# A change to a kernel

A Trainium2 kernel in Tile for eight cores. Each change is traced through the code before it is run; then its result is given, and at the end why.

## The inputs

From the reference program:

~~~python
kernel_name = 'mk_adj_preln_d2_adj_r2_f7a256'
~~~

The reference program's inputs, by name, type and shape, before any split over the cores:

~~~text
x: bfloat16 [4096, 512]
adj: bfloat16 [4096, 4096]
L0_gnn_key: bfloat16 [4096, 512]
L0_gnn_value: bfloat16 [4096, 512]
L0_gnn_Wq: bfloat16 [512, 512]
L0_gnn_bq: bfloat16 [512]
L0_gnn_Wk: bfloat16 [512, 512]
L0_gnn_bk: bfloat16 [512]
L0_gnn_Wv: bfloat16 [512, 512]
L0_gnn_bv: bfloat16 [512]
L0_gnn_Wm: bfloat16 [512, 512]
L0_gnn_bm: bfloat16 [512]
L1_gnn_weight: bfloat16 [512, 512]
L1_gnn_bias: bfloat16 [512]
~~~

## The kernel

This version passes the check below.

~~~python
from contextlib import ExitStack
import concourse.bass as bass
import concourse.tile as tile
from concourse import mybir
from concourse.masks import make_identity
BF = mybir.dt.bfloat16
F32 = mybir.dt.float32
U32 = mybir.dt.uint32
U16 = mybir.dt.uint16
ALU = mybir.AluOpType
ACT = mybir.ActivationFunctionType
GROUPS = [list(range(8))]
DOWN = 1e-9
S0 = DOWN / 64.0
THR = 1e-5 * DOWN
def input_shard_spec():
    cores = ("core_a", "core_b", "hbm")
    return {"L0_gnn_Wm": (cores, None)}
def kernel(tc, ins, outs):
    nc = tc.nc
    x_d, adj_d = ins["x"], ins["adj"]
    out_d = outs[0]
    pid = nc.partition_id()
    def rows(ap):
        return ap.rearrange("(q r j) d -> q r j d", q=4, r=16, j=64)
    with (
        tc.tile_pool(name="const", bufs=1) as const,
        tc.tile_pool(name="big", bufs=1) as big,
        tc.psum_pool(name="psA", bufs=4) as psA,
        tc.psum_pool(name="psV", bufs=2) as psV,
        tc.psum_pool(name="psT", bufs=2) as psT,
        ExitStack() as ctx,
    ):
        ctx.enter_context(tc.manual_schedule(engines={mybir.EngineType.PE, mybir.EngineType.SP}))
        keyT = [big.tile([128, 8, 512], BF, name=f"keyT{q}", offset=q * 8192) for q in range(4)]
        val = [big.tile([128, 8, 2, 512], BF, name=f"val{h}", offset=32768 + h * 16384) for h in range(2)]
        warm = const.tile([128, 512], BF, name="lb")
        nc.vector.memset(warm[:], 0.0)
        ident = const.tile([128, 128], BF, name="ident")
        make_identity(nc, ident[:])
        ones = const.tile([1, 128], BF, name="ones")
        nc.gpsimd.memset(ones[:], 1.0)
        mhalf = const.tile([128, 4], F32, name="mhalf")
        nc.gpsimd.memset(mhalf[:], -0.5)
        qkT = const.tile([128, 4, 512], BF, name="qkT")
        xb = const.tile([128, 4, 512], BF, name="xb")
        wl = const.tile([128, 4, 512], BF, name="wl")
        W2g = const.tile([128, 8, 320], BF, name="W2g")
        brow = const.tile([1, 1024], BF, name="brow")
        c_s = const.tile([128, 4], F32, name="c_s")
        bqk_s = const.tile([128, 4], F32, name="bqk_s")
        def mm(ps, lhsT, rhs, start, stop):
            nc.tensor.matmul(ps, lhsT, rhs, start=start, stop=stop)
        evac_n = [0]
        def evac(out, in_):
            evac_n[0] += 1
            if evac_n[0] % 2:
                nc.scalar.copy(out, in_)
            else:
                nc.vector.tensor_copy(out, in_)
        def transposes(src):
            ps = psT.tile([128, 512], BF, name="tp")
            for a in range(4):
                nc.tensor.transpose(ps[:, a * 128 : a * 128 + 128], src[:, a * 128 : a * 128 + 128], ident[:])
            return ps
        work = ctx.enter_context(tc.tile_pool(name="work", bufs=2))
        av = rows(adj_d)
        def load_adj(t):
            rr, par = divmod(t, 2)
            a = work.tile([128, 4096], BF, name="adj", bufs=3)
            if t == 1:
                nc.gpsimd.tensor_copy(a[0:1, 0:2], kTl[3][0:1, 0:2])
            for q in range(4):
                nc.sync.dma_start(
                    a[q * 32 : q * 32 + 32, :],
                    av[q, bass.ds(pid * 2 + rr, 1), :, :].rearrange("r (j u) m -> j u (r m)", u=2)[:, par, :],
                )
            return a
        def load_val(engine, h):
            v = rows(ins["L0_gnn_value"])
            for q in range(4):
                engine.dma_start(
                    val[h][q * 32 : q * 32 + 32, :, :, :].rearrange("p r u d -> p r (u d)"),
                    v[q, 8 * h : 8 * h + 8, :, :].rearrange("r (j u) d -> j r (u d)", u=2),
                )
        with tc.tile_pool(name="head", bufs=1) as hp:
            with tc.collective(replica_groups=GROUPS, shared_outs=[k[:] for k in keyT] + [W2g[:]], sems=5) as cc:
                kt = hp.tile([128, 1, 4, 512], BF, name="kt")
                nc.sync.dma_start(
                    kt[:], ins["L0_gnn_key"].rearrange("(q i k) d -> k i q d", q=4, i=8)[:, bass.ds(pid, 1), :, :]
                )
                wq = hp.tile([128, 4, 512], BF, name="wq")
                wk = hp.tile([128, 4, 512], BF, name="wk")
                wv = hp.tile([128, 4, 512], BF, name="wv")
                wm = hp.tile([64, 512], BF, name="wm")
                for w_, n in ((wq, "L0_gnn_Wq"), (wk, "L0_gnn_Wk"), (wv, "L0_gnn_Wv")):
                    nc.scalar.dma_start(w_[:], ins[n].rearrange("(p k) d -> p k d", p=128))
                vecs = hp.tile([128, 3, 4], BF, name="vecs")
                for n, b in enumerate(["L0_gnn_bq", "L0_gnn_bk", "L0_gnn_bv"]):
                    nc.gpsimd.dma_start(vecs[:, n, :], ins[b].rearrange("(p k) -> p k", p=128))
                nc.gpsimd.dma_start(brow[:, 0:512], ins["L0_gnn_bm"].rearrange("(a p) -> a p", a=1))
                nc.gpsimd.dma_start(brow[:, 512:1024], ins["L1_gnn_bias"].rearrange("(a p) -> a p", a=1))
                xv = rows(x_d)
                for q in range(4):
                    nc.sync.dma_start(
                        xb[q * 32 : q * 32 + 32, :, :].rearrange("p (r u) d -> p r (u d)", u=2),
                        xv[q, bass.ds(pid * 2, 2), :, :].rearrange("r (j u) d -> j r (u d)", u=2),
                    )
                nc.sync.dma_start(wm[:], ins["L0_gnn_Wm"][:, :])
                adjs = [load_adj(0)]
                def bcast(sem, dst, src):
                    inc = cc.remote_dma_broadcast_einops(dst, src, remote_sem=cc.sems[sem], repeat="R p f -> S p R f")
                    cc.wait_inc(cc.sems[sem], inc, acquire=[dst])
                ps = psA.tile([128, 512], F32, name="sc")
                for k in range(8):
                    mm(ps[:], warm[:, 0:128], warm[:], True, True)
                kTl = []
                for q in range(4):
                    ps = transposes(kt[:, 0, q, :])
                    k_ = hp.tile([128, 512], BF, name=f"kTl{q}")
                    evac(k_[:], ps[:])
                    bcast(q, keyT[q][:], k_[:])
                    kTl.append(k_)
                st = hp.tile([128, 4, 6], F32, name="st")
                mv = hp.tile([128, 4, 2], F32, name="mv")
                for t in range(4):
                    nc.vector.bn_stats(st[:, t, :], xb[:, t, :])
                for t in range(4):
                    nc.vector.bn_aggr(mv[:, t, :], st[:, t, :])
                ve = hp.tile([128, 4], F32, name="ve")
                nc.vector.tensor_scalar(ve[:], mv[:, :, 1], 1e-5, None, ALU.add)
                rs = hp.tile([128, 4], F32, name="rs")
                nc.gpsimd.tensor_tensor(rs[:], ve[:], mhalf[:], ALU.pow)
                nm = hp.tile([128, 4], F32, name="nm")
                nc.vector.scalar_tensor_tensor(nm[:], mv[:, :, 0], -1.0, rs[:], ALU.mult, ALU.mult)
                h = []
                for t in range(4):
                    h_ = hp.tile([128, 512], BF, name=f"h{t}")
                    if t % 2:
                        nc.scalar.activation(h_[:], xb[:, t, :], ACT.Relu, bias=nm[:, t : t + 1], scale=rs[:, t : t + 1])
                    else:
                        nc.vector.tensor_scalar(
                            h_[:], xb[:, t, :], rs[:, t : t + 1], nm[:, t : t + 1], ALU.mult, ALU.add
                        )
                    h.append(h_)
                M = hp.tile([128, 4, 512], BF, name="M")
                for a in range(4):
                    ps = psA.tile([128, 512], F32, name="sc")
                    for k in range(4):
                        mm(ps[:], wq[:, k, a * 128 : a * 128 + 128], wk[:, k, :], k == 0, k == 3)
                    evac(M[:, a, :], ps[:])
                u_b = hp.tile([128, 4], BF, name="u_b")
                psu = psV.tile([128, 512], F32, name="pv")
                for g, w_ in ((0, wk), (1, wq)):
                    for a in range(4):
                        for k in range(4):
                            mm(
                                psu[:, g * 4 + a : g * 4 + a + 1],
                                w_[:, k, a * 128 : a * 128 + 128],
                                vecs[:, g, k : k + 1],
                                k == 0,
                                k == 3,
                            )
                nc.vector.tensor_scalar(bqk_s[:], psu[:, 0:4], S0, None, ALU.mult)
                nc.vector.tensor_copy(u_b[:], psu[:, 4:8])
                bB = hp.tile([128, 4, 128], BF, name="bB")
                nc.vector.tensor_copy(bB[:], vecs[:, 0, :].unsqueeze(2).to_broadcast([128, 4, 128]))
                hT = hp.tile([128, 4, 512], BF, name="hT")
                for t in range(4):
                    ps = transposes(h[t][:])
                    dst = hT[:, :, t * 128 : t * 128 + 128]
                    src = ps[:].rearrange("p (a n) -> p a n", a=4)
                    if t % 2:
                        nc.scalar.activation(dst, src, ACT.Relu)
                    else:
                        nc.vector.tensor_scalar(dst, src, 0.0, None, ALU.max)
                wmT = hp.tile([128, 4, 64], BF, name="wmT")
                ps = psT.tile([128, 512], BF, name="tp")
                for k in range(4):
                    nc.tensor.transpose(
                        ps[:, k * 64 : k * 64 + 64], wm[:].rearrange("o (p k) -> o p k", k=4)[:, :, k], ident[0:64, 0:64]
                    )
                nc.vector.tensor_copy(wmT[:], ps[:, 0:256].rearrange("p (k o) -> p k o", k=4))
                for kb in range(4):
                    ps = psA.tile([128, 512], F32, name="sc")
                    for a in range(4):
                        mm(ps[:], M[:, a, kb * 128 : kb * 128 + 128], hT[:, a, :], a == 0, a == 3)
                    if kb % 2:
                        nc.vector.tensor_scalar(qkT[:, kb, :], ps[:], S0, bqk_s[:, kb : kb + 1], ALU.mult, ALU.add)
                    else:
                        nc.scalar.activation(qkT[:, kb, :], ps[:], ACT.Identity, bias=bqk_s[:, kb : kb + 1], scale=S0)
                psc = psV.tile([128, 512], F32, name="pv")
                for t in range(4):
                    for a in range(4):
                        mm(psc[:, t : t + 1], hT[:, a, t * 128 : t * 128 + 128], u_b[:, a : a + 1], a == 0, False)
                    for k in range(4):
                        mm(psc[:, t : t + 1], bB[:, k, :], vecs[:, 1, k : k + 1], False, k == 3)
                nc.vector.tensor_scalar(c_s[:], psc[:, 0:4], S0, None, ALU.mult)
                w2l = hp.tile([128, 320], BF, name="w2l")
                nc.gpsimd.memset(w2l[:, 256:320], 0.0)
                ps = psV.tile([128, 512], F32, name="pv")
                for a in range(4):
                    for k in range(4):
                        mm(ps[:, a * 64 : a * 64 + 64], wv[:, k, a * 128 : a * 128 + 128], wmT[:, k, :], k == 0, k == 3)
                for k in range(4):
                    mm(ps[0:1, 256:320], vecs[:, 2, k : k + 1], wmT[:, k, :], k == 0, k == 3)
                nc.vector.tensor_copy(w2l[:, 0:256], ps[:, 0:256])
                nc.vector.tensor_copy(w2l[0:1, 256:320], ps[0:1, 256:320])
                bcast(4, W2g[:], w2l[:])
                adjs.append(load_adj(1))
                nc.gpsimd.tensor_copy(val[0][0:1, 0, 0, 0:2], kTl[3][0:1, 0:2])
                load_val(nc.gpsimd, 0)
                adjs.append(load_adj(2))
        mid = ctx.enter_context(tc.tile_pool(name="mid", bufs=1, reuse_waits="tile"))
        PTs = [mid.tile([128, 4, 1024], BF, name=f"PT{t}") for t in range(2)]
        SUP = [mid.tile([128, 8, 512], BF, name=f"sup{t}") for t in range(2)]
        adjT = [mid.tile([128, 16, 4, 64], BF, name=f"adjT{t}") for t in range(2)]
        lb = warm
        def load_adjq(t):
            rr, par = divmod(t, 2)
            a = work.tile([128, 4, 1024], BF, name="adj", bufs=3)
            for q in range(4):
                nc.sync.dma_start(
                    a[q * 32 : q * 32 + 32, :, :],
                    av[:, bass.ds(pid * 2 + rr, 1), :, q * 1024 : q * 1024 + 1024].rearrange(
                        "b r (j u) m -> j u b (r m)", u=2
                    )[:, par],
                )
            return a
        def transpose_adj(a, dst):
            d = dst[:].rearrange("p r b f -> p r (b f)").bitcast(U32).rearrange("p r (b n) -> p r b n", b=4)
            for bn in range(4):
                nc.vector.transpose(d[:, :, bn, :], a[:, bn, :].bitcast(U32).rearrange("p (r j) -> p r j", r=16))
        chains = []
        def tick():
            for c in list(chains):
                c[0] -= 1
                if c[0] == 0:
                    try:
                        c[0] = next(c[1])
                    except StopIteration:
                        chains.remove(c)
        mx, w = {}, {}
        def scores(t, q):
            a = adjs[t]
            if q == 0:
                mx[t] = work.tile([128, 4], F32, name="mx")
                w[t] = []
            t1 = work.tile([128, 1024], BF, name="t1")
            for c in range(2):
                ps = psA.tile([128, 512], F32, name="sc")
                for kb in range(4):
                    mm(
                        ps[:],
                        qkT[:, kb, t * 128 : t * 128 + 128],
                        keyT[q][:, 4 * c : 4 * c + 4, kb * 128 : kb * 128 + 128],
                        kb == 0,
                        kb == 3,
                    )
                nc.scalar.activation(t1[:, c * 512 : c * 512 + 512], ps[:], ACT.Identity, bias=c_s[:, t : t + 1])
            w_ = work.tile([128, 1024], BF, name="w", bufs=6)
            nc.vector.tensor_tensor(w_[:], t1[:], a[:, q * 1024 : q * 1024 + 1024], ALU.mult)
            mk = work.tile([128, 1024], BF, name="mk")
            if q % 2:
                nc.scalar.activation(mk[:], w_[:], ACT.Abs)
            else:
                nc.vector.tensor_scalar(mk[:].bitcast(U16), w_[:].bitcast(U16), 0x7FFF, None, ALU.bitwise_and)
            nc.vector.tensor_scalar(mk[:], mk[:], THR, None, ALU.is_lt)
            nc.vector.tensor_tensor_reduce(
                w_[:], w_[:], mk[:], 1.0 / DOWN, -3.0e38, ALU.subtract, ALU.max, mx[t][:, q : q + 1]
            )
            w[t].append(w_)
        def softmax(t):
            nmx = work.tile([128, 1], F32, name="nmx")
            nc.vector.tensor_reduce(nmx[:], mx[t][:], mybir.AxisListType.X, ALU.max, negate=True)
            ds = work.tile([128, 4], F32, name="ds")
            PT = PTs[t % 2]
            for q in range(4):
                nc.scalar.activation(w[t][q][:], w[t][q][:], ACT.Exp, bias=nmx[:], accum_out=ds[:, q : q + 1])
                tp = work.tile([128, 512], U32, name="tpq", bufs=3)
                nc.vector.transpose(
                    tp[:].rearrange("p (n r) -> p r n", r=16), w[t][q][:].bitcast(U32).rearrange("p (r j) -> p r j", r=16)
                )
                for bn in range(4):
                    nc.sync.dma_start(PT[q * 32 : q * 32 + 32, bn, :].bitcast(U32), tp[bn * 32 : bn * 32 + 32, :])
            return PT, ds
        pv_ps = {}
        def attend(t, PT, k):
            if k == 0:
                pv_ps[t] = psV.tile([128, 512], F32, name="pv")
            P4 = PT[:].rearrange("p b (n r u) -> p (b n) r u", r=16, u=2)
            for i in range(8 * k, 8 * k + 8):
                r, u = divmod(i, 2)
                mm(pv_ps[t][:], P4[:, :, r, u], val[r // 8][:, r % 8, u, :], i == 0, i == 31)
        def chain(t, ds, cc, sem, dst):
            den = work.tile([128, 1], F32, name="den")
            nc.vector.tensor_reduce(den[:], ds[:], mybir.AxisListType.X, ALU.add)
            rden = work.tile([128, 1], F32, name="rden")
            nc.vector.reciprocal(rden[:], den[:])
            o = work.tile([128, 512], BF, name="o", bufs=1)
            nc.scalar.activation(o[:], pv_ps[t][:], ACT.Copy, scale=rden[:])
            yield 1
            pt = transposes(o[:])
            oT = work.tile([128, 512], BF, name="oT", bufs=1)
            nc.scalar.copy(oT[:], pt[:])
            yield 1
            ps = psV.tile([128, 512], F32, name="pv")
            for a in range(4):
                mm(ps[:], oT[:, a * 128 : a * 128 + 128], W2g[:, :, a * 64 : a * 64 + 64], a == 0, a == 3)
            x1 = work.tile([128, 512], F32, name="x1", bufs=1)
            nc.vector.tensor_tensor(x1[:], ps[:], xb[:, t, :], ALU.add)
            st = work.tile([128, 6], F32, name="ln_st")
            nc.vector.bn_stats(st[:], x1[:])
            mv = work.tile([128, 2], F32, name="ln_mv")
            nc.vector.bn_aggr(mv[:], st[:])
            ve = work.tile([128, 1], F32, name="ln_ve")
            nc.vector.tensor_scalar(ve[:], mv[:, 1:2], 1e-5, None, ALU.add)
            rs = work.tile([128, 1], F32, name="ln_rs")
            nc.gpsimd.tensor_tensor(rs[:], ve[:], mhalf[:, 0:1], ALU.pow)
            nm = work.tile([128, 1], F32, name="ln_nm")
            nc.vector.scalar_tensor_tensor(nm[:], mv[:, 0:1], -1.0, rs[:], ALU.mult, ALU.mult)
            h2 = work.tile([128, 512], BF, name="h2", bufs=1)
            nc.scalar.activation(h2[:], x1[:], ACT.Relu, bias=nm[:], scale=rs[:])
            yield 2
            pt = transposes(h2[:])
            h2T = work.tile([128, 512], BF, name="h2T", bufs=1)
            nc.scalar.copy(h2T[:], pt[:])
            yield 1
            ps2 = psV.tile([128, 512], F32, name="pv")
            for a in range(4):
                mm(ps2[:], h2T[:, a * 128 : a * 128 + 128], wl[:, a, :], a == 0, a == 3)
            sl = work.tile([128, 512], BF, name="supl")
            nc.scalar.copy(sl[:], ps2[:])
            inc = cc.remote_dma_broadcast_einops(dst[:], sl[:], remote_sem=sem, repeat="R p f -> S p R f")
            cc.wait_inc(sem, inc, acquire=[dst[:]])
            nc.gpsimd.tensor_tensor(xb[:, t, :], x1[:], lb[:], ALU.add)
        def start_chain(*args):
            c = chain(*args)
            chains.append([next(c), c])
        def gather(t, n, first, last):
            rr, u = divmod(t, 2)
            v = adjT[n][:].rearrange("p r b (n u) -> p r (b n) u", u=2)
            for R in range(8):
                mm(acc[n][:], v[:, 2 * R + rr, :, u], SUP[t][:, R, :], first and R == 0, last and R == 7)
        with tc.collective(replica_groups=GROUPS, shared_outs=[SUP[0][:], SUP[1][:]], sems=2) as cc:
            for q in range(4):
                scores(0, q)
            s0 = softmax(0)
            load_val(nc.sync, 1)
            for q in range(4):
                scores(1, q)
                if q == 2:
                    bb = work.tile([128, 512], BF, name="bb", bufs=1)
                    ps = psV.tile([128, 512], F32, name="pv")
                    mm(ps[:], ones[:], W2g[0:1, :, 256:320], True, False)
                    mm(ps[:], ones[:], brow[:, 0:512], False, True)
                    nc.scalar.copy(bb[:], ps[:])
                    ps = psV.tile([128, 512], F32, name="pv")
                    mm(ps[:], ones[:], brow[:, 512:1024], True, True)
                    nc.scalar.copy(lb[:], ps[:])
                    for t in range(4):
                        nc.gpsimd.tensor_tensor(xb[:, t, :], xb[:, t, :], bb[:], ALU.add)
            aq0 = load_adjq(0)
            nc.sync.dma_start(wl[:], ins["L1_gnn_weight"].rearrange("(k p) d -> p k d", p=128))
            s1 = softmax(1)
            adjs.append(load_adj(3))
            scores(2, 0)
            scores(2, 1)
            attend(0, s0[0], 0)
            scores(2, 2)
            attend(0, s0[0], 1)
            scores(2, 3)
            attend(0, s0[0], 2)
            attend(0, s0[0], 3)
            s2 = softmax(2)
            aq1 = load_adjq(1)
            transpose_adj(aq0, adjT[0])
            start_chain(0, s0[1], cc, cc.sems[0], SUP[0])
            for q in range(4):
                scores(3, q)
                tick()
                attend(1, s1[0], q)
                tick()
            s3 = softmax(3)
            transpose_adj(aq1, adjT[1])
            start_chain(1, s1[1], cc, cc.sems[1], SUP[1])
            for k in range(4):
                attend(2, s2[0], k)
                tick()
            acc = [psA.tile([128, 512], F32, name="sc") for _ in range(4)]
            gather(0, 0, True, False)
            tick()
            assert not chains
        for t in (2, 3):
            SUP.append(big.tile([128, 8, 512], BF, name=f"sup{t}", offset=(t - 2) * 8192))
            adjT.append(big.tile([128, 16, 4, 64], BF, name=f"adjT{t}", offset=t * 8192))
        for t in (2, 3):
            transpose_adj(load_adjq(t), adjT[t])
        FIN = [big.tile([128, 8, 512], BF, name=f"fin{n}", offset=32768 + n * 8192) for n in range(4)]
        with tc.collective(replica_groups=GROUPS, shared_outs=[SUP[2][:], SUP[3][:]], sems=2) as cc:
            start_chain(2, s2[1], cc, cc.sems[0], SUP[2])
            for k in range(4):
                attend(3, s3[0], k)
                tick()
            start_chain(3, s3[1], cc, cc.sems[1], SUP[3])
            for t in range(2):
                for n in range(4):
                    if t or n:
                        gather(t, n, t == 0, False)
                        tick()
            assert not chains
        ov = rows(out_d)
        with tc.collective(replica_groups=GROUPS, shared_outs=[f[:] for f in FIN], sems=4) as cc:
            for n in range(4):
                gather(2, n, False, False)
            for n in range(4):
                gather(3, n, False, True)
                nc.vector.tensor_tensor(xb[:, n, :], acc[n][:], xb[:, n, :], ALU.add)
                inc = cc.remote_dma_broadcast_einops(
                    FIN[n][:], xb[:, n, :], remote_sem=cc.sems[n], repeat="R p f -> S p R f"
                )
                cc.wait_inc(cc.sems[n], inc, acquire=[FIN[n][:]])
                rr, par = divmod(n, 2)
                on = ov.rearrange("q (R r) (j u) d -> r u q j R d", r=2, u=2)[rr, par]
                for q in range(4):
                    nc.sync.dma_start(on[q], FIN[n][q * 32 : q * 32 + 32, :, :])
~~~

## The check

Each version is built for the chip and then run in the instruction-level simulator with its race detector on. The run must end, and the outputs must be finite and agree with the reference within bounds. A version can fail by a data race, a semaphore race, a deadlock, NaN or inf, wrong values, a read of memory that it has not written, or a refusal by the build. The simulator fills memory that was never written with NaN and refuses most reads of bytes that still belong to an earlier tile. Tile gives a tile its slot at its first write; tiles of one tag take their slots in the order in which the code first writes them, while other ready work may be reordered; a deadlock over slots is found when the kernel is built.

## Change 1, to the kernel above

~~~diff
--- before.py
+++ after.py
@@ -9,6 +9,7 @@
 U16 = mybir.dt.uint16
 ALU = mybir.AluOpType
 ACT = mybir.ActivationFunctionType
+E = mybir.EngineType
 GROUPS = [list(range(8))]
 DOWN = 1e-9
 S0 = DOWN / 64.0
@@ -31,7 +32,7 @@
         tc.psum_pool(name="psT", bufs=2) as psT,
         ExitStack() as ctx,
     ):
-        ctx.enter_context(tc.manual_schedule(engines={mybir.EngineType.PE, mybir.EngineType.SP}))
+        ctx.enter_context(tc.manual_schedule(engines={E.PE, E.SP, E.Activation, E.DVE, E.Pool}))
         keyT = [big.tile([128, 8, 512], BF, name=f"keyT{q}", offset=q * 8192) for q in range(4)]
         val = [big.tile([128, 8, 2, 512], BF, name=f"val{h}", offset=32768 + h * 16384) for h in range(2)]
         warm = const.tile([128, 512], BF, name="lb")
@@ -68,8 +69,6 @@
         def load_adj(t):
             rr, par = divmod(t, 2)
             a = work.tile([128, 4096], BF, name="adj", bufs=3)
-            if t == 1:
-                nc.gpsimd.tensor_copy(a[0:1, 0:2], kTl[3][0:1, 0:2])
             for q in range(4):
                 nc.sync.dma_start(
                     a[q * 32 : q * 32 + 32, :],
@@ -83,134 +82,120 @@
                     val[h][q * 32 : q * 32 + 32, :, :, :].rearrange("p r u d -> p r (u d)"),
                     v[q, 8 * h : 8 * h + 8, :, :].rearrange("r (j u) d -> j r (u d)", u=2),
                 )
+        wm = const.tile([64, 512], BF, name="wm")
+        wmT = const.tile([128, 4, 64], BF, name="wmT")
+        w2l = const.tile([128, 320], BF, name="w2l")
+        wv = wl
+        vecs = const.tile([128, 3, 4], BF, name="vecs")
         with tc.tile_pool(name="head", bufs=1) as hp:
-            with tc.collective(replica_groups=GROUPS, shared_outs=[k[:] for k in keyT] + [W2g[:]], sems=5) as cc:
-                kt = hp.tile([128, 1, 4, 512], BF, name="kt")
+            cc = ctx.enter_context(ExitStack())
+            ccA = cc.enter_context(
+                tc.collective(replica_groups=GROUPS, shared_outs=[k[:] for k in keyT] + [W2g[:]], sems=5)
+            )
+            def bcast(sem, dst, src):
+                inc = ccA.remote_dma_broadcast_einops(dst, src, remote_sem=ccA.sems[sem], repeat="R p f -> S p R f")
+                ccA.wait_inc(ccA.sems[sem], inc, acquire=[dst])
+            wq = hp.tile([128, 4, 512], BF, name="wq")
+            wk = hp.tile([128, 4, 512], BF, name="wk")
+            nc.scalar.dma_start(wq[:], ins["L0_gnn_Wq"].rearrange("(p k) d -> p k d", p=128))
+            xv = rows(x_d)
+            for q in range(4):
                 nc.sync.dma_start(
-                    kt[:], ins["L0_gnn_key"].rearrange("(q i k) d -> k i q d", q=4, i=8)[:, bass.ds(pid, 1), :, :]
-                )
-                wq = hp.tile([128, 4, 512], BF, name="wq")
-                wk = hp.tile([128, 4, 512], BF, name="wk")
-                wv = hp.tile([128, 4, 512], BF, name="wv")
-                wm = hp.tile([64, 512], BF, name="wm")
-                for w_, n in ((wq, "L0_gnn_Wq"), (wk, "L0_gnn_Wk"), (wv, "L0_gnn_Wv")):
-                    nc.scalar.dma_start(w_[:], ins[n].rearrange("(p k) d -> p k d", p=128))
-                vecs = hp.tile([128, 3, 4], BF, name="vecs")
-                for n, b in enumerate(["L0_gnn_bq", "L0_gnn_bk", "L0_gnn_bv"]):
-                    nc.gpsimd.dma_start(vecs[:, n, :], ins[b].rearrange("(p k) -> p k", p=128))
-                nc.gpsimd.dma_start(brow[:, 0:512], ins["L0_gnn_bm"].rearrange("(a p) -> a p", a=1))
-                nc.gpsimd.dma_start(brow[:, 512:1024], ins["L1_gnn_bias"].rearrange("(a p) -> a p", a=1))
-                xv = rows(x_d)
-                for q in range(4):
-                    nc.sync.dma_start(
-                        xb[q * 32 : q * 32 + 32, :, :].rearrange("p (r u) d -> p r (u d)", u=2),
-                        xv[q, bass.ds(pid * 2, 2), :, :].rearrange("r (j u) d -> j r (u d)", u=2),
-                    )
-                nc.sync.dma_start(wm[:], ins["L0_gnn_Wm"][:, :])
-                adjs = [load_adj(0)]
-                def bcast(sem, dst, src):
-                    inc = cc.remote_dma_broadcast_einops(dst, src, remote_sem=cc.sems[sem], repeat="R p f -> S p R f")
-                    cc.wait_inc(cc.sems[sem], inc, acquire=[dst])
+                    xb[q * 32 : q * 32 + 32, :, :].rearrange("p (r u) d -> p r (u d)", u=2),
+                    xv[q, bass.ds(pid * 2, 2), :, :].rearrange("r (j u) d -> j r (u d)", u=2),
+                )
+            nc.sync.dma_start(wk[:], ins["L0_gnn_Wk"].rearrange("(p k) d -> p k d", p=128))
+            kt = hp.tile([128, 1, 4, 512], BF, name="kt")
+            nc.sync.dma_start(
+                kt[:], ins["L0_gnn_key"].rearrange("(q i k) d -> k i q d", q=4, i=8)[:, bass.ds(pid, 1), :, :]
+            )
+            for n, b in enumerate(["L0_gnn_bq", "L0_gnn_bk", "L0_gnn_bv"]):
+                nc.gpsimd.dma_start(vecs[:, n, :], ins[b].rearrange("(p k) -> p k", p=128))
+            nc.gpsimd.dma_start(brow[:, 0:512], ins["L0_gnn_bm"].rearrange("(a p) -> a p", a=1))
+            nc.gpsimd.dma_start(brow[:, 512:1024], ins["L1_gnn_bias"].rearrange("(a p) -> a p", a=1))
+            nc.gpsimd.memset(w2l[:, 256:320], 0.0)
+            adjs = [load_adj(0)]
+            ps = psA.tile([128, 512], F32, name="sc")
+            for k in range(15):
+                mm(ps[:], warm[:, 0:128], warm[:], True, True)
+            st = hp.tile([128, 4, 6], F32, name="st")
+            mv = hp.tile([128, 4, 2], F32, name="mv")
+            for t in range(4):
+                nc.vector.bn_stats(st[:, t, :], xb[:, t, :])
+            for t in range(4):
+                nc.vector.bn_aggr(mv[:, t, :], st[:, t, :])
+            ve = hp.tile([128, 4], F32, name="ve")
+            nc.vector.tensor_scalar(ve[:], mv[:, :, 1], 1e-5, None, ALU.add)
+            M = hp.tile([128, 4, 512], BF, name="M")
+            kTl = []
+            for a in range(4):
                 ps = psA.tile([128, 512], F32, name="sc")
-                for k in range(8):
-                    mm(ps[:], warm[:, 0:128], warm[:], True, True)
-                kTl = []
-                for q in range(4):
-                    ps = transposes(kt[:, 0, q, :])
-                    k_ = hp.tile([128, 512], BF, name=f"kTl{q}")
-                    evac(k_[:], ps[:])
-                    bcast(q, keyT[q][:], k_[:])
-                    kTl.append(k_)
-                st = hp.tile([128, 4, 6], F32, name="st")
-                mv = hp.tile([128, 4, 2], F32, name="mv")
-                for t in range(4):
-                    nc.vector.bn_stats(st[:, t, :], xb[:, t, :])
-                for t in range(4):
-                    nc.vector.bn_aggr(mv[:, t, :], st[:, t, :])
-                ve = hp.tile([128, 4], F32, name="ve")
-                nc.vector.tensor_scalar(ve[:], mv[:, :, 1], 1e-5, None, ALU.add)
-                rs = hp.tile([128, 4], F32, name="rs")
-                nc.gpsimd.tensor_tensor(rs[:], ve[:], mhalf[:], ALU.pow)
-                nm = hp.tile([128, 4], F32, name="nm")
-                nc.vector.scalar_tensor_tensor(nm[:], mv[:, :, 0], -1.0, rs[:], ALU.mult, ALU.mult)
-                h = []
-                for t in range(4):
-                    h_ = hp.tile([128, 512], BF, name=f"h{t}")
-                    if t % 2:
-                        nc.scalar.activation(h_[:], xb[:, t, :], ACT.Relu, bias=nm[:, t : t + 1], scale=rs[:, t : t + 1])
-                    else:
+                for k in range(4):
+                    mm(ps[:], wq[:, k, a * 128 : a * 128 + 128], wk[:, k, :], k == 0, k == 3)
+                nc.scalar.copy(M[:, a, :], ps[:])
+                ps = transposes(kt[:, 0, a, :])
+                k_ = hp.tile([128, 512], BF, name=f"kTl{a}")
+                nc.scalar.copy(k_[:], ps[:])
+                bcast(a, keyT[a][:], k_[:])
+                kTl.append(k_)
+                if a == 0:
+                    rs = hp.tile([128, 4], F32, name="rs")
+                    nc.gpsimd.tensor_tensor(rs[:], ve[:], mhalf[:], ALU.pow)
+                    nm = hp.tile([128, 4], F32, name="nm")
+                    nc.vector.scalar_tensor_tensor(nm[:], mv[:, :, 0], -1.0, rs[:], ALU.mult, ALU.mult)
+                    h = []
+                    for t in range(4):
+                        h_ = hp.tile([128, 512], BF, name=f"h{t}")
                         nc.vector.tensor_scalar(
                             h_[:], xb[:, t, :], rs[:, t : t + 1], nm[:, t : t + 1], ALU.mult, ALU.add
                         )
-                    h.append(h_)
-                M = hp.tile([128, 4, 512], BF, name="M")
-                for a in range(4):
-                    ps = psA.tile([128, 512], F32, name="sc")
-                    for k in range(4):
-                        mm(ps[:], wq[:, k, a * 128 : a * 128 + 128], wk[:, k, :], k == 0, k == 3)
-                    evac(M[:, a, :], ps[:])
-                u_b = hp.tile([128, 4], BF, name="u_b")
-                psu = psV.tile([128, 512], F32, name="pv")
-                for g, w_ in ((0, wk), (1, wq)):
-                    for a in range(4):
-                        for k in range(4):
-                            mm(
-                                psu[:, g * 4 + a : g * 4 + a + 1],
-                                w_[:, k, a * 128 : a * 128 + 128],
-                                vecs[:, g, k : k + 1],
-                                k == 0,
-                                k == 3,
-                            )
-                nc.vector.tensor_scalar(bqk_s[:], psu[:, 0:4], S0, None, ALU.mult)
-                nc.vector.tensor_copy(u_b[:], psu[:, 4:8])
-                bB = hp.tile([128, 4, 128], BF, name="bB")
-                nc.vector.tensor_copy(bB[:], vecs[:, 0, :].unsqueeze(2).to_broadcast([128, 4, 128]))
-                hT = hp.tile([128, 4, 512], BF, name="hT")
-                for t in range(4):
-                    ps = transposes(h[t][:])
-                    dst = hT[:, :, t * 128 : t * 128 + 128]
-                    src = ps[:].rearrange("p (a n) -> p a n", a=4)
-                    if t % 2:
-                        nc.scalar.activation(dst, src, ACT.Relu)
-                    else:
-                        nc.vector.tensor_scalar(dst, src, 0.0, None, ALU.max)
-                wmT = hp.tile([128, 4, 64], BF, name="wmT")
-                ps = psT.tile([128, 512], BF, name="tp")
-                for k in range(4):
-                    nc.tensor.transpose(
-                        ps[:, k * 64 : k * 64 + 64], wm[:].rearrange("o (p k) -> o p k", k=4)[:, :, k], ident[0:64, 0:64]
-                    )
-                nc.vector.tensor_copy(wmT[:], ps[:, 0:256].rearrange("p (k o) -> p k o", k=4))
-                for kb in range(4):
-                    ps = psA.tile([128, 512], F32, name="sc")
-                    for a in range(4):
-                        mm(ps[:], M[:, a, kb * 128 : kb * 128 + 128], hT[:, a, :], a == 0, a == 3)
-                    if kb % 2:
-                        nc.vector.tensor_scalar(qkT[:, kb, :], ps[:], S0, bqk_s[:, kb : kb + 1], ALU.mult, ALU.add)
-                    else:
-                        nc.scalar.activation(qkT[:, kb, :], ps[:], ACT.Identity, bias=bqk_s[:, kb : kb + 1], scale=S0)
-                psc = psV.tile([128, 512], F32, name="pv")
-                for t in range(4):
-                    for a in range(4):
-                        mm(psc[:, t : t + 1], hT[:, a, t * 128 : t * 128 + 128], u_b[:, a : a + 1], a == 0, False)
-                    for k in range(4):
-                        mm(psc[:, t : t + 1], bB[:, k, :], vecs[:, 1, k : k + 1], False, k == 3)
-                nc.vector.tensor_scalar(c_s[:], psc[:, 0:4], S0, None, ALU.mult)
-                w2l = hp.tile([128, 320], BF, name="w2l")
-                nc.gpsimd.memset(w2l[:, 256:320], 0.0)
-                ps = psV.tile([128, 512], F32, name="pv")
+                        h.append(h_)
+            nc.scalar.copy(wm[0:1, 0:2], kTl[3][0:1, 0:2])
+            nc.sync.dma_start(wm[:], ins["L0_gnn_Wm"][:, :])
+            nc.sync.dma_start(wv[:], ins["L0_gnn_Wv"].rearrange("(p k) d -> p k d", p=128))
+            adjs.append(load_adj(1))
+            load_val(nc.sync, 0)
+            adjs.append(load_adj(2))
+            hT = hp.tile([128, 4, 512], BF, name="hT")
+            for t in range(4):
+                ps = transposes(h[t][:])
+                dst = hT[:, :, t * 128 : t * 128 + 128]
+                src = ps[:].rearrange("p (a n) -> p a n", a=4)
+                if t % 2:
+                    nc.scalar.activation(dst, src, ACT.Relu)
+                else:
+                    nc.vector.tensor_scalar(dst, src, 0.0, None, ALU.max)
+            u_b = hp.tile([128, 4], BF, name="u_b")
+            psu = psV.tile([128, 512], F32, name="pv")
+            for g, w_ in ((0, wk), (1, wq)):
                 for a in range(4):
                     for k in range(4):
-                        mm(ps[:, a * 64 : a * 64 + 64], wv[:, k, a * 128 : a * 128 + 128], wmT[:, k, :], k == 0, k == 3)
+                        mm(
+                            psu[:, g * 4 + a : g * 4 + a + 1],
+                            w_[:, k, a * 128 : a * 128 + 128],
+                            vecs[:, g, k : k + 1],
+                            k == 0,
+                            k == 3,
+                        )
+            nc.vector.tensor_scalar(bqk_s[:], psu[:, 0:4], S0, None, ALU.mult)
+            nc.vector.tensor_copy(u_b[:], psu[:, 4:8])
+            bB = hp.tile([128, 4, 128], BF, name="bB")
+            nc.vector.tensor_copy(bB[:], vecs[:, 0, :].unsqueeze(2).to_broadcast([128, 4, 128]))
+            for kb in range(4):
+                ps = psA.tile([128, 512], F32, name="sc")
+                for a in range(4):
+                    mm(ps[:], M[:, a, kb * 128 : kb * 128 + 128], hT[:, a, :], a == 0, a == 3)
+                if kb % 2:
+                    nc.vector.tensor_scalar(qkT[:, kb, :], ps[:], S0, bqk_s[:, kb : kb + 1], ALU.mult, ALU.add)
+                else:
+                    nc.scalar.activation(qkT[:, kb, :], ps[:], ACT.Identity, bias=bqk_s[:, kb : kb + 1], scale=S0)
+            psc = psV.tile([128, 512], F32, name="pv")
+            for t in range(4):
+                for a in range(4):
+                    mm(psc[:, t : t + 1], hT[:, a, t * 128 : t * 128 + 128], u_b[:, a : a + 1], a == 0, False)
                 for k in range(4):
-                    mm(ps[0:1, 256:320], vecs[:, 2, k : k + 1], wmT[:, k, :], k == 0, k == 3)
-                nc.vector.tensor_copy(w2l[:, 0:256], ps[:, 0:256])
-                nc.vector.tensor_copy(w2l[0:1, 256:320], ps[0:1, 256:320])
-                bcast(4, W2g[:], w2l[:])
-                adjs.append(load_adj(1))
-                nc.gpsimd.tensor_copy(val[0][0:1, 0, 0, 0:2], kTl[3][0:1, 0:2])
-                load_val(nc.gpsimd, 0)
-                adjs.append(load_adj(2))
+                    mm(psc[:, t : t + 1], bB[:, k, :], vecs[:, 1, k : k + 1], False, k == 3)
+            nc.vector.tensor_scalar(c_s[:], psc[:, 0:4], S0, None, ALU.mult)
         mid = ctx.enter_context(tc.tile_pool(name="mid", bufs=1, reuse_waits="tile"))
         PTs = [mid.tile([128, 4, 1024], BF, name=f"PT{t}") for t in range(2)]
         SUP = [mid.tile([128, 8, 512], BF, name=f"sup{t}") for t in range(2)]
@@ -240,13 +225,49 @@
                         c[0] = next(c[1])
                     except StopIteration:
                         chains.remove(c)
-        mx, w = {}, {}
+        mx, w, ds, nmx = {}, {}, {}, {}
+        open_q = []
+        exps = []
+        trs = []
+        def finish_quarter(mid=None):
+            if not open_q:
+                if mid:
+                    mid()
+                return
+            t, q, w_, mk = open_q.pop()
+            nc.vector.tensor_scalar(mk[:], mk[:], THR, None, ALU.is_lt)
+            if mid:
+                mid()
+            nc.vector.tensor_tensor_reduce(
+                w_[:], w_[:], mk[:], 1.0 / DOWN, -3.0e38, ALU.subtract, ALU.max, mx[t][:, q : q + 1]
+            )
+            if q == 3:
+                nmx[t] = work.tile([128, 1], F32, name="nmx")
+                nc.vector.tensor_reduce(nmx[t][:], mx[t][:], mybir.AxisListType.X, ALU.max, negate=True)
+                ds[t] = work.tile([128, 4], F32, name="ds")
+                exps.extend((t, k) for k in range(4))
+        def exponentials(n):
+            for t, q in exps[:n]:
+                nc.scalar.activation(w[t][q][:], w[t][q][:], ACT.Exp, bias=nmx[t][:], accum_out=ds[t][:, q : q + 1])
+            trs.extend(exps[:n])
+            del exps[:n]
+        def shuffles(n):
+            for t, q in trs[:n]:
+                tp = work.tile([128, 512], U32, name="tpq", bufs=3)
+                nc.vector.transpose(
+                    tp[:].rearrange("p (n r) -> p r n", r=16), w[t][q][:].bitcast(U32).rearrange("p (r j) -> p r j", r=16)
+                )
+                for bn in range(4):
+                    nc.sync.dma_start(
+                        PTs[t % 2][q * 32 : q * 32 + 32, bn, :].bitcast(U32), tp[bn * 32 : bn * 32 + 32, :]
+                    )
+            del trs[:n]
         def scores(t, q):
             a = adjs[t]
             if q == 0:
                 mx[t] = work.tile([128, 4], F32, name="mx")
                 w[t] = []
-            t1 = work.tile([128, 1024], BF, name="t1")
+            t1 = work.tile([128, 1024], BF, name="t1", bufs=3)
             for c in range(2):
                 ps = psA.tile([128, 512], F32, name="sc")
                 for kb in range(4):
@@ -258,52 +279,39 @@
                         kb == 3,
                     )
                 nc.scalar.activation(t1[:, c * 512 : c * 512 + 512], ps[:], ACT.Identity, bias=c_s[:, t : t + 1])
+            if open_q and open_q[0][1] % 2 == 0:
+                nc.scalar.activation(open_q[0][3][:], open_q[0][2][:], ACT.Abs)
             w_ = work.tile([128, 1024], BF, name="w", bufs=6)
             nc.vector.tensor_tensor(w_[:], t1[:], a[:, q * 1024 : q * 1024 + 1024], ALU.mult)
             mk = work.tile([128, 1024], BF, name="mk")
-            if q % 2:
-                nc.scalar.activation(mk[:], w_[:], ACT.Abs)
-            else:
-                nc.vector.tensor_scalar(mk[:].bitcast(U16), w_[:].bitcast(U16), 0x7FFF, None, ALU.bitwise_and)
-            nc.vector.tensor_scalar(mk[:], mk[:], THR, None, ALU.is_lt)
-            nc.vector.tensor_tensor_reduce(
-                w_[:], w_[:], mk[:], 1.0 / DOWN, -3.0e38, ALU.subtract, ALU.max, mx[t][:, q : q + 1]
-            )
+            def magnitude():
+                if q % 2:
+                    nc.vector.tensor_scalar(mk[:].bitcast(U16), w_[:].bitcast(U16), 0x7FFF, None, ALU.bitwise_and)
+            finish_quarter(magnitude)
+            open_q.append((t, q, w_, mk))
             w[t].append(w_)
-        def softmax(t):
-            nmx = work.tile([128, 1], F32, name="nmx")
-            nc.vector.tensor_reduce(nmx[:], mx[t][:], mybir.AxisListType.X, ALU.max, negate=True)
-            ds = work.tile([128, 4], F32, name="ds")
-            PT = PTs[t % 2]
-            for q in range(4):
-                nc.scalar.activation(w[t][q][:], w[t][q][:], ACT.Exp, bias=nmx[:], accum_out=ds[:, q : q + 1])
-                tp = work.tile([128, 512], U32, name="tpq", bufs=3)
-                nc.vector.transpose(
-                    tp[:].rearrange("p (n r) -> p r n", r=16), w[t][q][:].bitcast(U32).rearrange("p (r j) -> p r j", r=16)
-                )
-                for bn in range(4):
-                    nc.sync.dma_start(PT[q * 32 : q * 32 + 32, bn, :].bitcast(U32), tp[bn * 32 : bn * 32 + 32, :])
-            return PT, ds
+            shuffles(2)
+            exponentials(2)
         pv_ps = {}
-        def attend(t, PT, k):
+        def attend(t, k):
             if k == 0:
                 pv_ps[t] = psV.tile([128, 512], F32, name="pv")
-            P4 = PT[:].rearrange("p b (n r u) -> p (b n) r u", r=16, u=2)
+            P4 = PTs[t % 2][:].rearrange("p b (n r u) -> p (b n) r u", r=16, u=2)
             for i in range(8 * k, 8 * k + 8):
                 r, u = divmod(i, 2)
                 mm(pv_ps[t][:], P4[:, :, r, u], val[r // 8][:, r % 8, u, :], i == 0, i == 31)
-        def chain(t, ds, cc, sem, dst):
+        def chain(t, cc, sem, dst, pace):
             den = work.tile([128, 1], F32, name="den")
-            nc.vector.tensor_reduce(den[:], ds[:], mybir.AxisListType.X, ALU.add)
+            nc.vector.tensor_reduce(den[:], ds[t][:], mybir.AxisListType.X, ALU.add)
             rden = work.tile([128, 1], F32, name="rden")
             nc.vector.reciprocal(rden[:], den[:])
             o = work.tile([128, 512], BF, name="o", bufs=1)
             nc.scalar.activation(o[:], pv_ps[t][:], ACT.Copy, scale=rden[:])
-            yield 1
+            yield pace[0]
             pt = transposes(o[:])
             oT = work.tile([128, 512], BF, name="oT", bufs=1)
             nc.scalar.copy(oT[:], pt[:])
-            yield 1
+            yield pace[1]
             ps = psV.tile([128, 512], F32, name="pv")
             for a in range(4):
                 mm(ps[:], oT[:, a * 128 : a * 128 + 128], W2g[:, :, a * 64 : a * 64 + 64], a == 0, a == 3)
@@ -321,11 +329,11 @@
             nc.vector.scalar_tensor_tensor(nm[:], mv[:, 0:1], -1.0, rs[:], ALU.mult, ALU.mult)
             h2 = work.tile([128, 512], BF, name="h2", bufs=1)
             nc.scalar.activation(h2[:], x1[:], ACT.Relu, bias=nm[:], scale=rs[:])
-            yield 2
+            yield pace[2]
             pt = transposes(h2[:])
             h2T = work.tile([128, 512], BF, name="h2T", bufs=1)
             nc.scalar.copy(h2T[:], pt[:])
-            yield 1
+            yield pace[3]
             ps2 = psV.tile([128, 512], F32, name="pv")
             for a in range(4):
                 mm(ps2[:], h2T[:, a * 128 : a * 128 + 128], wl[:, a, :], a == 0, a == 3)
@@ -342,67 +350,94 @@
             v = adjT[n][:].rearrange("p r b (n u) -> p r (b n) u", u=2)
             for R in range(8):
                 mm(acc[n][:], v[:, 2 * R + rr, :, u], SUP[t][:, R, :], first and R == 0, last and R == 7)
+        for q in range(4):
+            scores(0, q)
+        scores(1, 0)
+        ps = psT.tile([128, 512], BF, name="tp")
+        for k in range(4):
+            nc.tensor.transpose(
+                ps[:, k * 64 : k * 64 + 64], wm[:].rearrange("o (p k) -> o p k", k=4)[:, :, k], ident[0:64, 0:64]
+            )
+        nc.vector.tensor_copy(wmT[:], ps[:, 0:256].rearrange("p (k o) -> p k o", k=4))
+        scores(1, 1)
+        ps = psV.tile([128, 512], F32, name="pv")
+        for a in range(4):
+            for k in range(4):
+                mm(ps[:, a * 64 : a * 64 + 64], wv[:, k, a * 128 : a * 128 + 128], wmT[:, k, :], k == 0, k == 3)
+        for k in range(4):
+            mm(ps[0:1, 256:320], vecs[:, 2, k : k + 1], wmT[:, k, :], k == 0, k == 3)
+        nc.vector.tensor_copy(w2l[:, 0:256], ps[:, 0:256])
+        nc.vector.tensor_copy(w2l[0:1, 256:320], ps[0:1, 256:320])
+        bcast(4, W2g[:], w2l[:])
+        cc.close()
         with tc.collective(replica_groups=GROUPS, shared_outs=[SUP[0][:], SUP[1][:]], sems=2) as cc:
-            for q in range(4):
-                scores(0, q)
-            s0 = softmax(0)
+            scores(1, 2)
+            scores(1, 3)
             load_val(nc.sync, 1)
-            for q in range(4):
-                scores(1, q)
-                if q == 2:
-                    bb = work.tile([128, 512], BF, name="bb", bufs=1)
-                    ps = psV.tile([128, 512], F32, name="pv")
-                    mm(ps[:], ones[:], W2g[0:1, :, 256:320], True, False)
-                    mm(ps[:], ones[:], brow[:, 0:512], False, True)
-                    nc.scalar.copy(bb[:], ps[:])
-                    ps = psV.tile([128, 512], F32, name="pv")
-                    mm(ps[:], ones[:], brow[:, 512:1024], True, True)
-                    nc.scalar.copy(lb[:], ps[:])
-                    for t in range(4):
-                        nc.gpsimd.tensor_tensor(xb[:, t, :], xb[:, t, :], bb[:], ALU.add)
-            aq0 = load_adjq(0)
-            nc.sync.dma_start(wl[:], ins["L1_gnn_weight"].rearrange("(k p) d -> p k d", p=128))
-            s1 = softmax(1)
             adjs.append(load_adj(3))
             scores(2, 0)
             scores(2, 1)
-            attend(0, s0[0], 0)
+            attend(0, 0)
             scores(2, 2)
-            attend(0, s0[0], 1)
+            aq0 = load_adjq(0)
+            nc.sync.dma_start(wl[:], ins["L1_gnn_weight"].rearrange("(k p) d -> p k d", p=128))
+            attend(0, 1)
+            bb = work.tile([128, 512], BF, name="bb", bufs=1)
+            ps = psV.tile([128, 512], F32, name="pv")
+            mm(ps[:], ones[:], W2g[0:1, :, 256:320], True, False)
+            mm(ps[:], ones[:], brow[:, 0:512], False, True)
+            nc.scalar.copy(bb[:], ps[:])
+            ps = psV.tile([128, 512], F32, name="pv")
+            mm(ps[:], ones[:], brow[:, 512:1024], True, True)
+            nc.scalar.copy(lb[:], ps[:])
+            for t in range(4):
+                nc.gpsimd.tensor_tensor(xb[:, t, :], xb[:, t, :], bb[:], ALU.add)
             scores(2, 3)
-            attend(0, s0[0], 2)
-            attend(0, s0[0], 3)
-            s2 = softmax(2)
+            attend(0, 2)
+            scores(3, 0)
+            attend(0, 3)
+            start_chain(0, cc, cc.sems[0], SUP[0], [2, 2, 5, 2])
+            scores(3, 1)
+            tick()
+            attend(1, 0)
+            tick()
+            scores(3, 2)
             aq1 = load_adjq(1)
+            tick()
+            attend(1, 1)
+            tick()
+            scores(3, 3)
+            tick()
+            finish_quarter()
+            exponentials(4)
             transpose_adj(aq0, adjT[0])
-            start_chain(0, s0[1], cc, cc.sems[0], SUP[0])
-            for q in range(4):
-                scores(3, q)
-                tick()
-                attend(1, s1[0], q)
-                tick()
-            s3 = softmax(3)
-            transpose_adj(aq1, adjT[1])
-            start_chain(1, s1[1], cc, cc.sems[1], SUP[1])
+            attend(1, 2)
+            tick()
+            attend(1, 3)
+            tick()
+            start_chain(1, cc, cc.sems[1], SUP[1], [1, 1, 2, 1])
+            shuffles(4)
             for k in range(4):
-                attend(2, s2[0], k)
+                attend(2, k)
                 tick()
             acc = [psA.tile([128, 512], F32, name="sc") for _ in range(4)]
+            transpose_adj(aq1, adjT[1])
             gather(0, 0, True, False)
             tick()
             assert not chains
         for t in (2, 3):
             SUP.append(big.tile([128, 8, 512], BF, name=f"sup{t}", offset=(t - 2) * 8192))
             adjT.append(big.tile([128, 16, 4, 64], BF, name=f"adjT{t}", offset=t * 8192))
-        for t in (2, 3):
-            transpose_adj(load_adjq(t), adjT[t])
+        aq = [load_adjq(t) for t in (2, 3)]
         FIN = [big.tile([128, 8, 512], BF, name=f"fin{n}", offset=32768 + n * 8192) for n in range(4)]
         with tc.collective(replica_groups=GROUPS, shared_outs=[SUP[2][:], SUP[3][:]], sems=2) as cc:
-            start_chain(2, s2[1], cc, cc.sems[0], SUP[2])
+            start_chain(2, cc, cc.sems[0], SUP[2], [1, 1, 2, 1])
             for k in range(4):
-                attend(3, s3[0], k)
+                attend(3, k)
                 tick()
-            start_chain(3, s3[1], cc, cc.sems[1], SUP[3])
+                if k > 1:
+                    transpose_adj(aq[k - 2], adjT[k])
+            start_chain(3, cc, cc.sems[1], SUP[3], [1, 1, 2, 1])
             for t in range(2):
                 for n in range(4):
                     if t or n:
@@ -413,7 +448,6 @@
         with tc.collective(replica_groups=GROUPS, shared_outs=[f[:] for f in FIN], sems=4) as cc:
             for n in range(4):
                 gather(2, n, False, False)
-            for n in range(4):
                 gather(3, n, False, True)
                 nc.vector.tensor_tensor(xb[:, n, :], acc[n][:], xb[:, n, :], ALU.add)
                 inc = cc.remote_dma_broadcast_einops(
~~~

### Trace

1. Inventory, in diff order.
 - `E` alias. `manual_schedule` grows from PE and SP to PE, SP, Activation, DVE and Pool.
 - `load_adj` loses its Pool marker copy.
 - `wm`, `wmT`, `w2l`, `vecs` move to `const`; `wv` becomes `wl`.
 - The first collective becomes `ccA` on an ExitStack, closed after `bcast(4, ...)`. Head loads, M, key transposes and broadcasts are interleaved.
 - `softmax` is split into `finish_quarter`, `exponentials`, `shuffles`; `t1` gets 3 slots. `mk` is written by ACT (even q) or DVE (odd q).
 - `chain` takes `pace`; chain 0 gets `[2, 2, 5, 2]`, the rest `[1, 1, 2, 1]`.
 - Main sequence reordered; wmT/w2l work moves between scores; `aq` transposes move into the second chain collective; the last two gather loops merge.

2. Head names. `wm` is written by `nc.scalar.copy(wm[0:1, 0:2], kTl[3]...)`, then by the SP load, then read by the PE after `scores(1, 0)`. `wv` (the bytes of `wl`) is loaded on SP and read by the w2l matmuls; the L1 weight is loaded over it later, at `scores(2, 2)`, a write-after-read that Tile tracks. `w2l[:, 256:320]` is zeroed on Pool before row 0 is overwritten. `vecs` is loaded before use. Each has its writer.

3. Does space hold? Per partition: `const` about 23.3 KB, `big` 65,536, `work` about 63.5 KB (adj 24,576; w 12,288; t1 6,144; tpq 6,144; mk 4,096; the rest), `mid` 49,152. About 201.5 KB against about 208 KiB, so there are some 11 KB left.

4. `w` has 6 slots and DVE is now in program order. Does w number n find n-6 already shuffled? Number 6, scores(1,2), needs w(0,0): its exponential is issued in scores(1,0), its shuffle in scores(1,1). Number 8 needs w(0,2), shuffled in scores(1,2). Number 12 needs w(1,2), shuffled in scores(2,2). Number 15 needs w(2,1), shuffled in scores(3,1). Each release precedes its need on DVE.

5. `mk`, 2 slots. For q=0, `ACT.Abs` runs in the next `scores` before `finish_quarter` applies `is_lt`; for q=1, `magnitude()` runs in its own `scores`. The final quarter (3,3) is odd, so its mk is written before the bare `finish_quarter()`. No mk is read unwritten.

6. `ds`, 2 slots. ds[2] is first written by the exponential in scores(3,0), while ds[0] is last read by `den` in `start_chain(0, ...)`, later in the code. ACT stalls on DVE; does DVE need that ACT instruction first? The DVE work in scores(3,0) has an empty `trs`, so no shuffle of (2,0) stands before `den`. DVE reaches `den` and ACT goes on. Likewise for ds[3]: between `exponentials(4)` and `den` of chain 1, DVE has only `transpose_adj(aq0, ...)`, which needs a DMA. A stall, not a cycle.

7. `adj`, 3 slots: adj(3) follows adj(0) (released in scores(0,3)), aq0 follows adj(1), aq1 follows adj(2), aq2 follows adj(3), aq3 follows aq0. PT[0] is rewritten by shuffles in scores(3,1), after `attend(0, 3)` on the PE; PT[1] in `shuffles(4)`, after `attend(1, 3)`. Both are in order.

8. The chains' ticks by hand. `start_chain(0)`: count 2. Tick 1 (scores(3,1)): 1. Tick 2 (attend(1,0)): stage 2, count 2. Tick 3: 1. Tick 4 (attend(1,1)): stage 3, which writes x1(0), count 5. Tick 5 (scores(3,3)): 4. Tick 6: 3. Tick 7 (attend(1,3)): 2. `start_chain(1)`: count 1. Tick 8 (attend(2,0)): chain 0 at 1; chain 1 stage 2, count 1. Tick 9 (attend(2,1)): chain 0 stage 4, count 2; chain 1 stage 3, which writes x1(1). Tick 10: both 1. Tick 11 (attend(2,3)): chain 0 stage 5, the end; chain 1 stage 4. Tick 12 (after gather): chain 1 stage 5. `assert not chains` holds.

9. Stage 3 of chain 1 thus comes before stage 5 of chain 0. Does any single-slot tile live across that? `x1 = work.tile([128, 512], F32, name="x1", bufs=1)`. x1(0) is last read by `nc.gpsimd.tensor_tensor(xb[:, t, :], x1[:], lb[:], ALU.add)` at the end of stage 5, tick 11. x1(1) is first written by the DVE add at tick 9 and needs that slot, so it waits for the Pool add.

10. Can the Pool add run ahead? Its operands x1(0), lb and xb are ready independently of chain 1. But Pool is now in `manual_schedule`, and ahead of it in code order stands chain 1's `nc.gpsimd.tensor_tensor(rs[:], ve[:], mhalf[:, 0:1], ALU.pow)` of tick 9. That needs `ve`, from `mv`, from `bn_stats` of x1(1). So x1(1) waits for the Pool add, the Pool add stands behind the Pool pow, and the pow waits for x1(1). The cycle closes with no dependence on timing or on which engine issues the broadcast.

11. PSUM gives a second knot at the same place. `pv` has 2 slots. At tick 9 one holds pv_ps[2], released only by `o` in `start_chain(2)`, which stands on ACT behind chain 0's `sl` copy. The other holds chain 1's `ps`, released by the blocked x1(1). Chain 0's `ps2` at tick 11 has no slot, so even a free Pool would leave the broadcast of `sl` stuck.

12. Was the order different before? Chain 0 had paces 1, 1, 2, 1 and eight ticks in the scores(3, q) loop, so it ended at the fifth, before `start_chain(1)`. The later pair: chain 2 reaches stage 5 on the fifth tick, while chain 3 reaches stage 3 on the sixth, so x1 is released in time there.

13. Remaining places. The merged last loop runs gather(2, n), then gather(3, n), into its own acc[n]; that stays consistent. `adjT[2]` and `adjT[3]` are transposed before gather(2, ...). The head pool closes while `ccA` is open; the printed lines do not show whether that matters.

14. Weighing: the x1 slot cycle is fixed by code order on DVE and Pool and is certain on every schedule; nothing found before it stops the build. The forecast is a deadlock over slots, met when the kernel is built.

Verdict before the run: it deadlocks (chance of passing: 3 in 100).

### Result

The version deadlocked.

~~~text
concourse.bass_interp.DeadlockException: Deadlock detected!
Tile pv_1096 (needed by I-1097, InstMatmult from kernel.py::54) is waiting for a slot of tag 'pv' (without tag= or offset=, a tile's tag is its name) of pool 'psV' (bufs=2); all of that tag's slots are held by pv_1030, pv_1061.
Tile x1_1066 (needed by I-1067, InstTensorTensor from kernel.py::319) is waiting for a slot of tag 'x1' (without tag= or offset=, a tile's tag is its name) of pool 'work' (bufs=1); all of that tag's slots are held by x1_937.
If the tiles on a line above must be live at the same time, raise bufs= for their tag or give some of them another tag.
Core 0, ins I-1069, InstBNStats from kernel.py::321 deadlocked waiting for instruction I-1067, InstTensorTensor from kernel.py::319 to complete in instruction I-1069
Core 0, ins I-1071, InstBNStatsAggregate from kernel.py::323 deadlocked waiting for instruction I-1069, InstBNStats from kernel.py::321 to complete in instruction I-1071
Core 0, ins I-1073, InstTensorScalarPtr from kernel.py::325 deadlocked waiting for instruction I-1071, InstBNStatsAggregate from kernel.py::323 to complete in instruction I-1073
Core 0, ins I-1075, InstTensorTensor from kernel.py::327 deadlocked waiting for instruction I-1073, InstTensorScalarPtr from kernel.py::325 to complete in instruction I-1075
Core 0, ins I-1077, InstTensorScalarPtr from kernel.py::329 deadlocked waiting for instruction I-1071, InstBNStatsAggregate from kernel.py::323 to complete in instruction I-1077
Core 0, ins I-1077, InstTensorScalarPtr from kernel.py::329 deadlocked waiting for instruction I-1075, InstTensorTensor from kernel.py::327 to complete in instruction I-1077
Core 0, ins I-1077, InstTensorScalarPtr from kernel.py::329 deadlocked waiting for instruction I-1073, InstTensorScalarPtr from kernel.py::325 to start in instruction I-1077
[cut]
~~~

## Trying a fix

Steps 9 to 11 found it. Likely x1_937 is chain 0's tile and x1_1066 chain 1's; likely pv_1030 is pv_ps[2], pv_1061 chain 1's ps, and pv_1096 chain 0's ps2. Two x1 slots free both lines and keep pace 5. The message is cut.

~~~diff
--- before.py
+++ after.py
@@ -316,5 +316,5 @@
             for a in range(4):
                 mm(ps[:], oT[:, a * 128 : a * 128 + 128], W2g[:, :, a * 64 : a * 64 + 64], a == 0, a == 3)
-            x1 = work.tile([128, 512], F32, name="x1", bufs=1)
+            x1 = work.tile([128, 512], F32, name="x1", bufs=2)
             nc.vector.tensor_tensor(x1[:], ps[:], xb[:, t, :], ALU.add)
             st = work.tile([128, 6], F32, name="ln_st")
~~~

Chain 1's DVE add gets its own slot and releases its pv tile, so ps2 follows and Pool reaches the xb add. The other single tiles keep their order: h2(0) and h2T(0) are each read before chain 1 overwrites them, because chain 0 is stepped first. The cost is 2,048 bytes of about 11 KB. The remaining risk is a fault after tick 11, or a race around the open first collective, that the build had hidden. Chance of passing: 83 in 100.

The patched version passed the check.

The pass confirms that the second `x1` slot breaks the cycle: `psV` still has 2 slots and the paces are unchanged, so the `pv` wait followed from the `x1` wait. It cures the fault for the check, adds no order, and gives up 2,048 bytes per partition; the patched version was not run on a chip. A shorter pace for chain 0 is another place to mend, untested, and would give up part of the change.

## Why change 1 failed

A tile that takes the only slot of its tag waits for the last reader of the tile before it. If that reader stands, on an engine kept in code order, behind work that needs the new tile, no order of events frees the slot. The rule comes from slot assignment at first write and from `manual_schedule`, which now covers Pool. Before the change chain 0 ended before `start_chain(1)`, and Pool was not held to code order.

On a chip. The build stops while the instructions are being ordered, so no program exists and nothing reaches a chip.

The trace in hindsight. Steps 8 to 10 decided it: the tick count, the one `x1` slot and the Pool pow ahead of the Pool add all hold.

Step 11 claims more than the code supports where it says "even a free Pool would leave the broadcast of `sl` stuck". By step 10's own account the operands of the Pool add are ready. A Pool free to take it first would release x1(0), x1(1) would take the slot, chain 1's `ps` would be read and released, and `ps2` would have its slot. The `pv` wait is a result of the `x1` wait, not a second knot: the patched version passes with 2 `pv` slots.

The passing run settles, for the check, the doubt of step 13 over closing the head pool while `ccA` is open. It also bears out that the slots of `w`, `mk`, `ds` and `adj` cause no deadlock, and that the space left in step 3 holds the second `x1` slot.

To carry over. When two interleaved generator chains share a tile with `bufs=1`, and their paces or engine scheduling change, count the ticks of the last read of the first chain's tile against the first write of the second's, and check whether that reader stands behind the second chain's work on an engine run in code order.
